# A change to a kernel

A Trainium2 kernel in raw Bass. Each change is traced through the code before it is run; then its result is given, and at the end why.

## The inputs

From the reference program:

~~~python
kernel_name = 'mk_vit_tower_postln_d1_tok_img768_r4_d856a1'
~~~

The reference program's inputs, by name, type and shape:

~~~text
x: float32 [16, 3, 96, 96]
L0_tok_pl_w: float32 [192, 3, 16, 16]
L0_tok_pl_b: float32 [192]
L0_tok_pl_dw: float32 [192, 1, 3, 3]
L0_tok_pl_pw: float32 [192, 192, 1, 1]
L0_tok_pl_pwb: float32 [192]
L0_tok_pg_w1: float32 [192, 768, 1, 1]
L0_tok_pg_b1: float32 [192]
L0_tok_pg_dw: float32 [192, 1, 3, 3]
L0_tok_pg_pw: float32 [192, 192, 1, 1]
L0_tok_pg_pwb: float32 [192]
L0_tok_pg_w2: float32 [192, 192, 1, 1]
L0_tok_pg_b2: float32 [192]
L0_tok_alpha: float32 [1, 192, 1, 1]
L0_tok_f1_dw: float32 [192, 1, 3, 3]
L0_tok_f1_pw: float32 [192, 192, 1, 1]
L0_tok_f1_pwb: float32 [192]
L0_tok_f2_dw: float32 [192, 1, 3, 3]
L0_tok_f2_pw: float32 [192, 192, 1, 1]
L0_tok_f2_pwb: float32 [192]
L0_tok_f3_dw: float32 [192, 1, 3, 3]
L0_tok_f3_pw: float32 [192, 192, 1, 1]
L0_tok_f3_pwb: float32 [192]
L0_tok_ln_g: float32 [192]
L0_tok_ln_b: float32 [192]
L0_tok_cls: float32 [1, 1, 192]
L0_attn_proj_w: float32 [192, 192]
L0_attn_proj_b: float32 [192]
L0_ffn_v_w: float32 [192]
L0_ffn_v_b: float32 []
L0_ffn_gate_w: float32 [192, 8]
L0_ffn_gate_b: float32 [8]
L0_ffn_w1: float32 [8, 192, 768]
L0_ffn_b1: float32 [8, 768]
L0_ffn_w2: float32 [8, 768, 192]
L0_ffn_b2: float32 [8, 192]
L0_ffn_out_w: float32 [2, 192]
L0_ffn_out_b: float32 [192]
L0_ffn_bk_scale: float32 [192]
~~~

## The kernel

This version passes the check below. Parts that the changes do not touch are left out, as marked.

~~~python
from contextlib import ExitStack
import numpy as np
import concourse.bass as bass
from concourse import mybir
F32 = mybir.dt.float32
F32R = mybir.dt.float32r
ALU = mybir.AluOpType
ACT = mybir.ActivationFunctionType
AX = mybir.AxisListType
P = 128
# ... lines 11 to 16 stand in the diff
KT = KP // P
TOK = NPX + B
HT = TOK // 2
NT = -(-TOK // P)
LAST = NPX - (NT - 1) * P
SEQ = G * G + 1
# ... lines 23 to 30 stand in the diff
for _name, _w in [("dw1", 27), ("dwf", 54), ("bias1", 3), ("bias2", 3), ("b_w2", 2), ("alpha", 2), ("fb", 6),
                  ("v_w", 2), ("bk", 2), ("out_b", 2), ("gate_w", 16), ("v_b", 1), ("b1", E * FK)]:
    V[_name] = _n
    _n += _w
NVEC = _n
def tower(nc, x, vec, rows, had, w1t, plw, pw, projw, cls, ident, pair, sel, w1, w2, b2, outw, out):
    with ExitStack() as ctx:
        def sb(name, shape, dt=F32):
            return ctx.enter_context(nc.sbuf_tensor(name, shape, dt))
        def sem(name):
            return ctx.enter_context(nc.semaphore(name))
        ps = ctx.enter_context(nc.psum_tensor("ps", [P, 8, 512], F32))
        psf = ps[:].rearrange("p k n -> p (k n)")
        vecs = sb("vecs", [P, NVEC])
# ... lines 45 to 47 left out
        x_s = sb("x_s", [P, KT, NPX])
        embed = sb("embed", [P, KT, 2 * D])
        pw_s = sb("pw_s", [P, 6, 2, D])
        proj_s = sb("proj_s", [P, 2, D])
        projb_s = sb("projb_s", [1, D])
        id_s = sb("id_s", [P, P])
# ... lines 54 to 56 left out
        conv = sb("conv", [P, 3, 3, NPX])
        act_a, act_b = conv[:, 0], conv[:, 1]
        loc = conv[:, 2]
        glob = sb("glob", [P, 2, NPX])
        gate = sb("gate", [P, 8])
# ... lines 62 to 68 left out
        zero = sb("zero", [P, P])
        ones = sb("ones", [1, P])
        attn = sb("attn", [P, D])
        xf = sb("xf", [P, 2, NT * P])
# ... lines 73 to 79 stand in the diff
        rk = sb("rk", [P, NT, E])
# ... lines 81 to 87 left out
        cb = conv[:].rearrange("p a t c -> p (a t c)")[:, 0:E * TOK].rearrange("p (e c) -> p e c", e=E)
        vw64 = sb("vw64", [P, 2, 64])
        w1raw = sb("w1raw", [P, 2, 2, F])
        w2raw = sb("w2raw", [P, 2, FK, D])
# ... lines 92 to 104 stand in the diff
        sw = sb("sw", [64, 2, 2])
        phi = sb("phi", [B, SEQ, 2])
# ... lines 107 to 120 stand in the diff
        gelu1 = sem("gelu1")
        dw_done = sem("dw_done")
        pw_mm = sem("pw_mm")
        pw_ev = sem("pw_ev")
        gates = sem("gates")
        mixed = sem("mixed")
        v_done = sem("v_done")
        a_done = sem("a_done")
        p_done = sem("p_done")
        zeroed = sem("zeroed")
        attn_mm = sem("attn_mm")
        tok_mm = sem("tok_mm")
        var_rdy = sem("var_rdy")
        rstd_rdy = sem("rstd_rdy")
        ht_rdy = sem("ht_rdy")
# ... lines 136 to 145 left out
        v_ev = sem("v_ev")
        vseq_rdy = sem("vseq_rdy")
# ... lines 148 to 155 stand in the diff
        hh_rdy = sem("hh_rdy")
        hl_rdy = sem("hl_rdy")
        l2_mm = sem("l2_mm")
        bk_w = sem("bk_w")
        bk_inv = sem("bk_inv")
        bk_rdy = sem("bk_rdy")
# ... lines 162 to 167 left out
        def vcol(name, i=0, rows=slice(0, P)):
            return vecs[rows, V[name] + i:V[name] + i + 1]
        A, LO, HI = slice(0, P), slice(0, DB), slice(DB, P)
        block = ctx.enter_context(nc.Block())
        def load_expert(q, e, slot):
            q.dma_start(w1raw[:, slot, 0, :], w1[e, 0:P, :]).then_inc(d_w[slot], 16)
            q.dma_start(w1raw[LO, slot, 1, :], w1[e, P:D, :]).then_inc(d_w[slot], 16)
            q.dma_start(w1raw[HI, slot, 1, :], w1[e, P:D, :]).then_inc(d_w[slot], 16)
            q.dma_start(w2raw[:, slot, :, :], w2[e]).then_inc(d_w[slot], 16)
# ... lines 177 to 193 stand in the diff
                n = P if t < NT - 1 else TOK - P * (NT - 1)
# ... lines 195 to 202 stand in the diff
                nc.gpsimd.tensor_tensor(sw[:, 1, :], ar[:, i, :], tr[:, i + 1, ::-1], ALU.mult).then_inc(p_done, 1)
                n += 2
                pool.wait_ge(p_done, n)
# ... lines 206 to 232 left out
            link(nc.gpsimd.tensor_scalar(ft[:], ft[:], 10.0, -10.0, ALU.min, ALU.max))
# ... lines 234 to 253 stand in the diff
                if n == 1:
                    spectral(pool)
        @block.scalar
# ... lines 257 to 264 stand in the diff
            act.dma_start(rowb[:], rows[0:1, 0:2 * D + E].to_broadcast([P, 2 * D + E])).then_inc(d_rows, 16)
            act.wait_ge(ow_zero, 1)
            for f in range(2):
                act.dma_start(ow[32 * f:32 * f + B, 0:D], outw[f:f + 1, :].to_broadcast([B, D])).then_inc(d_ffn, 16)
                act.dma_start(bkr[32 * f:32 * f + B, :],
                              rows[0:1, 2 * D + E:3 * D + E].to_broadcast([B, D])).then_inc(d_ffn, 16)
                act.dma_start(b2_s[E * f:E * f + E, 0:D], b2).then_inc(d_ffn, 16)
            act.wait_ge(d_vec, 16)
# ... lines 273 to 315 stand in the diff
            nc.scalar.copy(xf[LO, 1, :], psf[LO, 0:NT * P]).then_inc(xf_rdy, 1)
# ... lines 317 to 344 stand in the diff
            with act.Fori(0, E // 2 - 1) as i:
# ... lines 346 to 353 left out
        def _(dve):
            n = 0
            def own(ins):
                nonlocal n
                n += 1
                ins.then_inc(v_done, 1)
                return n
# ... lines 361 to 371 left out
            dve.wait_ge(a_done, 1)
            link(nc.vector.tensor_scalar(gate[:, 2:4], gate[:, 0:2], 1.0, 0.5, ALU.add, ALU.mult))
# ... lines 374 to 389 stand in the diff
                        else:
# ... lines 391 to 417 stand in the diff
                dve.wait_ge(v_done, n)
# ... lines 419 to 427 left out
            for t, r in px_tiles:
                own(nc.vector.tensor_scalar(zt[r, t, :], ps[r, t, 0:D], mv[r, t, 0:1], rstd[r, t:t + 1],
                                            ALU.subtract, ALU.mult))
            dve.wait_ge(v_done, n)
            dve.wait_ge(d_rows, 16)
            dve.wait_ge(a_done, 2)
            dve.wait_ge(d_cls, 16)
            own(nc.vector.tensor_tensor(rowb[:, D:2 * D], rowb[:, D:2 * D], attn[:], ALU.add))
            cr = slice(LAST, LAST + B)
            own(nc.vector.tensor_tensor(zt[cr, NT - 1, :], cls_s[cr, :], attn[cr, :], ALU.add))
# ... lines 438 to 456 left out
            nc.vector.tensor_tensor(xl[:], bank6, xh[:].bitcast(F32), ALU.subtract).then_inc(xs_rdy, 1)
            link(nc.vector.tensor_copy(xbh[:], bank0))
# ... lines 459 to 475 stand in the diff
            cand = lg[:].unsqueeze(2).to_broadcast([P, NT, E, E])
# ... lines 477 to 484 left out
            dve.wait_ge(v_done, n)
            own(nc.vector.tensor_reduce(rk[:], lgt[:], AX.X, ALU.add))
# ... lines 487 to 493 stand in the diff
                                                op0=ALU.is_lt, op1=ALU.mult))
            link(nc.vector.tensor_reduce(sc[:, 1, :], comb[:], AX.X, ALU.add))
            link(nc.vector.reciprocal(sc[:, 2, :], sc[:, 1, :]))
            link(nc.vector.tensor_tensor(comb[:], comb[:], sc[:, 2, :].unsqueeze(2).to_broadcast([P, NT, E]), ALU.mult))
# ... lines 498 to 504 stand in the diff
            dve.wait_ge(v_done, n)
# ... lines 506 to 520 stand in the diff
            nc.vector.tensor_copy(ar[:, :, 1], vseq[:]).then_inc(vseq_rdy, 1)
            nc.vector.tensor_scalar(ar[:, :, 0], vseq[:], -1.0, None, ALU.mult).then_inc(vseq_rdy, 1)
            dve.wait_ge(d_ffn, 96)
            for f in range(2):
                r = slice(32 * f, 32 * f + B)
                nc.vector.tensor_tensor(ow[r, 0:D], ow[r, 0:D], bkr[r, :], ALU.mult).then_inc(ow_rdy, 1)
            for e in range(1, E, 2):
                dve.wait_ge(cb_mm, e + 1)
# ... lines 529 to 552 stand in the diff
            nc.vector.reciprocal(wi[:, 5:6], wi[:, 4:5]).then_inc(bk_inv, 1)
            pair_of_experts(E // 2 - 1, True)
            dve.wait_ge(yt_mm, 1)
            for t, r in full[:-1] + [(q, slice(0, TOK - q * P))]:
                bank, off = t // 2, (t % 2) * D
# ... lines 558 to 561 left out
            for t, r in full:
                nc.vector.tensor_scalar(zt[r, t, :], zt[r, t, :], mv[r, t, 0:1], rstd[r, t:t + 1],
                                        ALU.subtract, ALU.mult).then_inc(fin_rdy, 1)
        @block.tensor
        def _(pe):
# ... lines 567 to 618 stand in the diff
                nc.tensor.transpose(ps[0:w, t, 0:P], act_b[:, 0, c], id_s[:])
                last = nc.tensor.transpose(ps[0:w, t, P:D], act_b[LO, 1, c], id_s[LO, 0:DB])
            last.then_inc(tok_mm, 1)
            for t in range(NT):
                pe.wait_ge(ht_rdy, 2 * t + 2)
                last = nc.tensor.transpose(psf[:, 6 * 512 + t * P:6 * 512 + (t + 1) * P], ht[:, t, 0:P], id_s[:])
            last.then_inc(xt_mm, 1)
            for t in range(NT):
                last = nc.tensor.transpose(psf[:, t * P:(t + 1) * P], ht[:, t, P:256], id_s[:])
# ... lines 628 to 642 left out
            def first_product(slot, k, hs):
                f = slice(k * P, (k + 1) * P)
                for h in range(2):
                    c = slice(h * HT, (h + 1) * HT)
                    o = ps[:, 2 * hs + h, 0:HT]
                    mm(o, w1h[:, slot, 0, f], xh[:, c], start=True, stop=False)
                    mm(o, w1h[:, slot, 0, f], xl[:, c], start=False, stop=False)
                    mm(o, w1l[:, slot, 0, f], xh[:, c], start=False, stop=False)
                    mm(o, w1h[:, slot, 1, f], xb[:, c], start=False, stop=False)
                    last = mm(o, w1l[LO, slot, 1, f], xb[LO, c], start=False, stop=True)
                return last
            def second_product(slot, k, r):
                for h in range(2):
                    c = slice(h * HT, (h + 1) * HT)
                    oa, ob = ps[:, 4 + h, 0:HT], ps[:, 6 + h, 0:HT]
                    mm(oa, w2s[:, slot, k, 0:P], hh[:, r, c], start=False, stop=False)
                    mm(oa, w2s[:, slot, k, 256:384], hh[:, r, c], start=False, stop=False)
                    mm(ob, w2s[:, slot, k, P:256], hh[:, r, c], start=False, stop=False)
                    mm(oa, w2s[:, slot, k, 0:P], hl[:, r, c], start=False, stop=False)
# ... lines 662 to 668 stand in the diff
            pe.wait_ge(comb_rdy, 1)
            for t in range(NT):
                last = nc.tensor.transpose(psf[0:2 * E, 6 * 512 + t * P:6 * 512 + (t + 1) * P], comb2f[:, t, :], id_s[:])
            last.then_inc(combt_mm, 1)
            pe.wait_ge(combt_rdy, 1)
            for e in range(E):
# ... lines 675 to 677 left out
                for h in range(2):
                    last = mm(ps[:, b + h, 0:HT], selr[:, e * P:(e + 1) * P], combt[:, h * HT:(h + 1) * HT],
# ... lines 680 to 684 left out
            for t in range(2):
# ... lines 686 to 709 stand in the diff
                mm(ps[:, 4 + h, 0:HT], ow[:, 0:P], gm[:, c], start=False, stop=True)
                last = mm(ps[:, 6 + h, 0:HT], ow[:, P:2 * P], gm[:, c], start=False, stop=True)
# ... lines 712 to 722 left out
    px = np.arange(256)[None, :]
# ... lines 724 to 729 left out
def kernel(**inputs):
# ... lines 731 to 757 left out
    put("out_b", parts(t["f_out_b"]))
# ... lines 759 to 766 stand in the diff
    pw = np.zeros((P, 6, 2, D), f32)
# ... lines 768 to 776 left out
    ident = np.eye(P, dtype=f32)
# ... lines 778 to 791 left out
    out = nc.dram_tensor("out_tokens", (TOK, D), F32, kind="ExternalOutput").ap()
# ... lines 793 to 797 stand in the diff
~~~

## The check

Each version is built for the chip and then run in the instruction-level simulator with its race detector on. The run must end, and the outputs must be finite and agree with the reference within bounds. A version can fail by a data race, a semaphore race, a deadlock, NaN or inf, wrong values, a read of memory that it has not written, or a refusal by the build. The simulator fills memory that was never written with NaN and refuses most reads of bytes that still belong to an earlier tile. The race detector takes semaphore waits and drains, with what follows from them, as order. Queue order serves between TensorE's matmuls and transposes, except in the row-tile case below; on another engine it does not order a compute instruction's write after an earlier compute instruction's read, whatever the distance. It also counts as data races, when nothing orders them, two engines on one PSUM bank and 32-partition quadrant, reads included; two matmuls from different row tiles of one tiling mode into one bank and quadrant; and two Pool instructions in which different Q7 cores both read or both write the same 16 partitions, the cores being counted from each operand's start partition. A wait on an engine's compute instruction covers its earlier compute instructions. Most reads of SBUF or PSUM bytes last written under another tensor's name are refused, padding included.

## Change 1, to the kernel above

~~~diff
--- before.py
+++ after.py
@@ -11,6 +11,7 @@
 B, CIN, PATCH, G = 16, 3, 16, 6
 NPX = G * G * B
 HPX = NPX // 2
+HB = B // 2
 D = 192
 DB = D - P
 KP = CIN * PATCH * PATCH
@@ -23,8 +24,10 @@
 E, F = 8, 768
 FK = F // P
 EPS = 1e-5
-LAG = 2
-RING = 3
+LAG = 4
+RING = 4
+PE_TAPS = [(-1, 0), (-1, -1), (-1, 1)]
+PE_HELPS = [(0, 1), (1, 0), (1, 1), (2, 0), (2, 1)]
 TAPS = [(0, 0)] + [(dy, dx) for dy in (-1, 0, 1) for dx in (-1, 0, 1) if (dy, dx) != (0, 0)]
 V = {}
 _n = 0
@@ -73,7 +76,6 @@
         xh = sb("xh", [P, TOK], F32R)
         xl = sb("xl", [P, TOK], F32R)
         xb = sb("xb", [P, TOK], F32R)
-        xbh = sb("xbh", [P, TOK], F32R)
         lg = sb("lg", [P, NT, E])
         lgt = sb("lgt", [P, NT, E, E])
         lge = sb("lge", [P, NT, E, E])
@@ -92,13 +94,15 @@
         w1h = sb("w1h", [P, 2, 2, F], F32R)
         w1l = sb("w1l", [P, 2, 2, F], F32R)
         w2s = sb("w2s", [P, 2, FK, 2 * D], F32R)
-        hg = sb("hg", [P, 2, TOK])
-        hw = sb("hw", [P, 2, TOK])
+        hgw = sb("hgw", [P, 4, TOK])
+        hg, hw = hgw[:, 0:2], hgw[:, 2:4]
+        diag = hgw[:].rearrange("p a c -> p (a c)")[:, 0:18 * P].rearrange("p (f t m k) -> p f t m k", f=3, t=2, m=3)
         hh = sb("hh", [P, RING, TOK], F32R)
         hl = sb("hl", [P, RING, TOK], F32R)
+        xbh = hh[:, RING - 1]
         b2_s = sb("b2_s", [2 * E, 2 * P])
         yt = x_s[:].rearrange("p k c -> p (k c)")[:, 0:2 * TOK].rearrange("p (t c) -> p t c", t=2)
-        vm = sb("vm", [64, TOK])
+        vm = x_s[:].rearrange("p k c -> p (k c)")[0:64, 3 * TOK:4 * TOK]
         vseq = sb("vseq", [64, SEQ])
         ar = sb("ar", [64, SEQ, 2])
         tr = sb("tr", [64, SEQ + 2, 2])
@@ -107,14 +111,17 @@
         zz = sb("zz", [B, 6, SEQ])
         wi = sb("wi", [B, 8])
         ft = sb("ft", [B, 2, SEQ])
-        gm = sb("gm", [48, TOK])
+        gm = x_s[:].rearrange("p k c -> p (k c)")[0:48, 2 * TOK:3 * TOK]
         ow = sb("ow", [48, 2 * P])
         bkr = sb("bkr", [48, D])
+        d_id = sem("ld_id")
         d_had, d_vec, d_plw, d_pw, d_misc, d_proj, d_ffn, d_cls, d_rows = [
             sem("ld_" + n) for n in ("had", "vec", "plw", "pw", "misc", "proj", "ffn", "cls", "rows")]
-        d_x = [sem(f"ld_x{k}") for k in range(KT)]
+        d_x = [sem(f"ld_x{k}") for k in range(4)]
         d_w = [sem("ld_w0"), sem("ld_w1")]
         d_out = sem("stored")
+        diag_rdy = sem("diag_rdy")
+        tap_mm = sem("tap_mm")
         had_mm = sem("had_mm")
         had_cp = sem("had_cp")
         emb_mm = sem("emb_mm")
@@ -148,8 +155,10 @@
         cb_mm = sem("cb_mm")
         cb_even = sem("cb_even")
         cb_odd = sem("cb_odd")
-        hi_rdy = sem("hi_rdy")
-        lo_rdy = sem("lo_rdy")
+        hi1 = sem("hi1")
+        hi2 = sem("hi2")
+        lo1 = sem("lo1")
+        lo2 = sem("lo2")
         l1_mm = sem("l1_mm")
         h_read = sem("h_read")
         hw_rdy = sem("hw_rdy")
@@ -177,17 +186,19 @@
         @block.sync
         def _(sp):
             sp.dma_start(had_s[:], had).then_inc(d_had, 16)
-            for k in range(KT):
-                sp.dma_start(x_s[:, k, :], x[k]).then_inc(d_x[k], 16)
+            sp.dma_start(embed[:, :, 0:D], plw).then_inc(d_plw, 16)
+            for g in range(2):
+                for kh in range(2):
+                    ks = slice(kh * KT // 2, (kh + 1) * KT // 2)
+                    sp.dma_start(x_s[:, ks, g * HPX:(g + 1) * HPX], x[g, :, ks, :]).then_inc(d_x[2 * g + kh], 16)
             sp.dma_start(pw_s[:], pw).then_inc(d_pw, 16)
-            sp.dma_start(id_s[:], ident).then_inc(d_misc, 16)
             sp.dma_start(pair_s[:], pair).then_inc(d_misc, 16)
             sp.dma_start(sel_s[:], sel).then_inc(d_misc, 16)
             load_expert(sp, 0, 0)
             load_expert(sp, 1, 1)
             for e in range(2, E):
-                sp.wait_ge(hi_rdy, 2 * (e - 1))
-                sp.wait_ge(lo_rdy, 3 * (e - 1))
+                sp.wait_ge(lo1, e - 1)
+                sp.wait_ge(lo2, 2 * (e - 1))
                 load_expert(sp, e, e % 2)
             for t in range(NT):
                 sp.wait_ge(fin_rdy, t + 1)
@@ -195,8 +206,10 @@
                 sp.dma_start(out[t * P:t * P + n, :], zt[0:n, t, :]).then_inc(d_out, 16)
             sp.wait_ge(d_out, 16 * NT)
         def spectral(pool):
-            n = 4
+            n = 3
             pool.wait_ge(vseq_rdy, 2)
+            nc.gpsimd.memset(gm, 0.0).then_inc(p_done, 1)
+            n += 1
             pool.wait_ge(p_done, n)
             for i in range(SEQ):
                 nc.gpsimd.tensor_tensor(sw[:, 0, :], tr[:, i, :], tr[:, i + 1, :], ALU.add).then_inc(p_done, 1)
@@ -234,20 +247,29 @@
             for f in range(2):
                 r = slice(32 * f, 32 * f + B)
                 mask = id_s[0:B, 0:B]
-                nc.gpsimd.tensor_tensor(gm[r, 0:NPX].rearrange("p (n b) -> p n b", b=B),
-                                        ft[:, f, 1:SEQ].unsqueeze(2).to_broadcast([B, SEQ - 1, B]),
-                                        mask.unsqueeze(1).to_broadcast([B, SEQ - 1, B]),
-                                        ALU.mult).then_inc(bk_rdy, 1)
+                for g in range(2):
+                    nc.gpsimd.tensor_tensor(
+                        gm[r, g * HPX:(g + 1) * HPX].rearrange("p (n b) -> p n b", b=HB),
+                        ft[:, f, 1:SEQ].unsqueeze(2).to_broadcast([B, SEQ - 1, HB]),
+                        mask[:, g * HB:(g + 1) * HB].unsqueeze(1).to_broadcast([B, SEQ - 1, HB]),
+                        ALU.mult).then_inc(bk_rdy, 1)
                 nc.gpsimd.tensor_tensor(gm[r, NPX:TOK], ft[:, f, 0:1].to_broadcast([B, B]), mask,
                                         ALU.mult).then_inc(bk_rdy, 1)
         @block.gpsimd
         def _(pool):
             nc.gpsimd.memset(neghalf[:], -0.5).then_inc(p_done, 1)
             nc.gpsimd.memset(tr[:], 0.0).then_inc(p_done, 1)
-            nc.gpsimd.memset(gm[:], 0.0).then_inc(p_done, 1)
             nc.gpsimd.memset(ow[:], 0.0).then_inc(ow_zero, 1)
-            pool.wait_ge(p_done, 3)
+            pool.wait_ge(p_done, 2)
             nc.gpsimd.memset(tr[:, 1:2, 0:1], 1.0).then_inc(p_done, 1)
+            pool.wait_ge(d_vec, 16)
+            pool.wait_ge(d_id, 16)
+            for f in range(3):
+                for t in range(2):
+                    for m, (dy, dx) in enumerate(PE_TAPS):
+                        tap = V["dwf"] + 18 * f + 9 * t + (dy + 1) * 3 + dx + 1
+                        nc.gpsimd.tensor_scalar(diag[:, f, t, m, :], id_s[:], vecs[:, tap:tap + 1], None,
+                                                ALU.mult).then_inc(diag_rdy, 1)
             for n in range(3):
                 pool.wait_ge(var_rdy, n + 1)
                 nc.gpsimd.tensor_tensor(rstd[:], var[:], neghalf[:], ALU.pow).then_inc(rstd_rdy, 1)
@@ -257,8 +279,7 @@
         def _(act):
             act.dma_start(w1t_s[:], w1t).then_inc(d_had, 16)
             act.dma_start(vecs[:], vec).then_inc(d_vec, 16)
-            for k in range(KT):
-                act.dma_start(embed[:, k, 0:D], plw[k]).then_inc(d_plw, 16)
+            act.dma_start(id_s[:], ident).then_inc(d_id, 16)
             act.dma_start(proj_s[:], projw[:, 0:2 * D].rearrange("p (t d) -> p t d", t=2)).then_inc(d_proj, 16)
             act.dma_start(projb_s[:], projw[0:1, 2 * D:3 * D]).then_inc(d_proj, 16)
             act.dma_start(cls_s[LAST:LAST + B, :], cls.to_broadcast([B, D])).then_inc(d_cls, 16)
@@ -273,43 +294,51 @@
             nc.scalar.activation(gate[:, 0:2], vecs[:, V["alpha"]:V["alpha"] + 2], ACT.Tanh).then_inc(a_done, 1)
             for pt in range(2):
                 act.wait_ge(had_mm, pt + 1)
-                b = 6 if pt == 0 else 4
+                b = 4 + 2 * pt
                 nc.scalar.copy(embed[:, pt:pt + 3:2, D:2 * D],
                                ps[:, b, 0:2 * D].rearrange("p (c n) -> p c n", c=2)).then_inc(had_cp, 1)
                 nc.scalar.copy(embed[:, 4 + pt, D:2 * D], ps[:, b + 1, 0:D]).then_inc(had_cp, 1)
-            act.wait_ge(emb_mm, 1)
-            for t in (1, 0, 2):
-                nc.scalar.activation(act_a[:, t, :].rearrange("p (h n) -> p h n", h=2), ps[:, 2 * t:2 * t + 2, 0:HPX],
-                                     ACT.Gelu, bias=vcol("bias1", t)).then_inc(gelu1, 1)
-            def evacuate(bank, dst, rows_, func, bias, scale=1.0):
-                nc.scalar.activation(dst.rearrange("p (h n) -> p h n", h=2), ps[rows_, bank:bank + 2, 0:HPX], func,
-                                     bias=bias, scale=scale).then_inc(pw_ev, 1)
-            act.wait_ge(pw_mm, 1)
-            evacuate(2, loc[:, 2, :], A, ACT.Gelu, vcol("bias2", 2))
-            evacuate(0, loc[HI, 1, :], HI, ACT.Gelu, vcol("bias2", 1, HI))
-            act.wait_ge(pw_mm, 2)
-            evacuate(6, loc[:, 0, :], A, ACT.Identity, vcol("bias2", 0))
-            evacuate(0, loc[LO, 1, :], LO, ACT.Identity, vcol("bias2", 1, LO))
-            act.wait_ge(gates, 1)
-            act.wait_ge(pw_mm, 3)
-            evacuate(4, glob[:, 0, :], A, ACT.Identity, gate[:, 6:7], gate[:, 2:3])
-            evacuate(6, glob[LO, 1, :], LO, ACT.Identity, gate[LO, 7:8], gate[LO, 3:4])
+            def px(g):
+                return slice(g * HPX, (g + 1) * HPX)
+            def embed_out(g):
+                for t in range(3):
+                    act.wait_ge(emb_mm, 3 * g + t + 1)
+                    nc.scalar.activation(act_a[:, t, px(g)], ps[:, 4 * g + t, 0:HPX], ACT.Gelu,
+                                         bias=vcol("bias1", t)).then_inc(gelu1, 1)
+            def evacuate(n, bank, dst, rows_, func, bias, scale=1.0):
+                act.wait_ge(pw_mm, n)
+                nc.scalar.activation(dst, ps[rows_, bank, 0:HPX], func, bias=bias, scale=scale).then_inc(pw_ev, 1)
+            def branches(g):
+                b, n = 4 * g, 6 * g
+                evacuate(n + 1, b + 2, loc[:, 2, px(g)], A, ACT.Gelu, vcol("bias2", 2))
+                evacuate(n + 2, b + 1, loc[HI, 1, px(g)], HI, ACT.Gelu, vcol("bias2", 1, HI))
+                evacuate(n + 3, b, loc[:, 0, px(g)], A, ACT.Identity, vcol("bias2", 0))
+                evacuate(n + 4, b + 1, loc[LO, 1, px(g)], LO, ACT.Identity, vcol("bias2", 1, LO))
+                if g == 0:
+                    act.wait_ge(gates, 1)
+                evacuate(n + 5, b + 2, glob[:, 0, px(g)], A, ACT.Identity, gate[:, 6:7], gate[:, 2:3])
+                evacuate(n + 6, b + 3, glob[LO, 1, px(g)], LO, ACT.Identity, gate[LO, 7:8], gate[LO, 3:4])
+            def fusion(f, g):
+                n, b = 12 + 4 * f + 2 * g, 4 * g
+                fn = ACT.Relu if f < 2 else ACT.Identity
+                evacuate(n + 1, b, act_b[:, 0, px(g)], A, fn, vcol("fb", 2 * f))
+                evacuate(n + 2, b + 1, act_b[LO, 1, px(g)], LO, fn, vcol("fb", 2 * f + 1, LO))
+            embed_out(0)
+            embed_out(1)
+            branches(0)
+            branches(1)
             for f in range(3):
-                b = 4 if f == 1 else 0
-                act.wait_ge(pw_mm, 4 + f)
-                fn = ACT.Relu if f < 2 else ACT.Identity
-                evacuate(b, act_b[:, 0, :], A, fn, vcol("fb", 2 * f))
-                evacuate(b + 2, act_b[LO, 1, :], LO, fn, vcol("fb", 2 * f + 1, LO))
+                for g in range(2):
+                    fusion(f, g)
             act.wait_ge(attn_mm, 1)
-            nc.scalar.copy(attn[:], ps[:, 5, 0:D]).then_inc(a_done, 1)
-            def split_hi(slot, part):
-                if part == 0:
-                    nc.scalar.copy(w1h[:, slot, :, :], w1raw[:, slot, :, :]).then_inc(hi_rdy, 1)
-                else:
-                    nc.scalar.copy(w2s[:, slot, :, 0:D], w2raw[:, slot, :, :]).then_inc(hi_rdy, 1)
+            nc.scalar.copy(attn[:], ps[:, 7, 0:D]).then_inc(a_done, 1)
+            def split_hi1(slot):
+                nc.scalar.copy(w1h[:, slot, :, :], w1raw[:, slot, :, :]).then_inc(hi1, 1)
+            def split_hi2(slot):
+                nc.scalar.copy(w2s[:, slot, :, 0:D], w2raw[:, slot, :, :]).then_inc(hi2, 1)
             act.wait_ge(d_w[0], 64)
-            split_hi(0, 0)
-            split_hi(0, 1)
+            split_hi1(0)
+            split_hi2(0)
             act.wait_ge(xt_mm, 1)
             nc.scalar.copy(xf[:, 0, :], psf[:, 6 * 512:6 * 512 + NT * P]).then_inc(xf_rdy, 1)
             act.wait_ge(xt_mm, 2)
@@ -317,28 +346,29 @@
             nc.scalar.sem_inc(h_read, 2)
             act.wait_ge(lg_max, 1)
             nc.scalar.activation(comb[:], lg[:], ACT.Exp).then_inc(lg_exp, 1)
-            def hidden(i, j, k):
-                s = i * 2 * FK + (j * FK + k)
-                sl = (j * FK + k)
-                act.wait_ge(l1_mm, s + 1)
+            def gelu(i, sl):
+                act.wait_ge(l1_mm, i * 2 * FK + (sl + 1))
                 nc.scalar.activation(hg[:, sl % 2, :].rearrange("p (h n) -> p h n", h=2),
                                      ps[:, 2 * (sl % 2):2 * (sl % 2) + 2, 0:HT], ACT.Gelu_apprx_tanh,
-                                     bias=vecs[:, bass.ds(i * 2 * FK + (V["b1"] + j * FK + k), 1)]
-                                     ).then_inc(h_read, 1)
-                act.wait_ge(hw_rdy, s + 1)
-                act.wait_ge(l2_mm, s + 1)
-                nc.scalar.copy(hh[:, sl % RING, :], hw[:, sl % 2, :]).then_inc(hh_rdy, 1)
+                                     bias=vecs[:, bass.ds(i * 2 * FK + (V["b1"] + sl), 1)]).then_inc(h_read, 1)
             def pair_of_experts(i, last):
-                for j in range(2):
-                    for k in range(FK):
-                        hidden(i, j, k)
-                        nxt = not (last and j == 1)
-                        if nxt and k in (1, 3):
-                            if k == 1:
-                                n_ld = (i + 1) * 64 if j == 0 else (i + 2) * 64
-                                act.wait_ge(d_w[1 - j], n_ld)
-                                act.wait_ge(l2_mm, i * 2 * FK + (j * FK + RING))
-                            split_hi(1 - j, k // 2)
+                for sl in range(2 * FK):
+                    j, k = divmod(sl, FK)
+                    s = i * 2 * FK + sl
+                    if not (last and sl == 2 * FK - 1):
+                        gelu(i, sl + 1)
+                    act.wait_ge(hw_rdy, s + 1)
+                    act.wait_ge(l2_mm, s + 1)
+                    nc.scalar.copy(hh[:, sl % RING, :], hw[:, sl % 2, :]).then_inc(hh_rdy, 1)
+                    if last and j == 1:
+                        continue
+                    if k == 0:
+                        act.wait_ge(d_w[1 - j], (i + 1 + j) * 64)
+                        split_hi1(1 - j)
+                    if k == 3:
+                        act.wait_ge(l2_mm, i * 2 * FK + (j * FK + RING))
+                        split_hi2(1 - j)
+            gelu(0, 0)
             for e in range(0, E, 2):
                 act.wait_ge(cb_mm, e + 1)
                 nc.scalar.copy(cb[:, e, :].rearrange("p (h n) -> p h n", h=2), ps[:, 4:6, 0:HT]).then_inc(cb_even, 1)
@@ -374,16 +404,17 @@
             link(nc.vector.tensor_scalar(gate[:, 0:2], gate[:, 2:4], -1.0, 1.0, ALU.mult, ALU.add))
             nc.vector.tensor_tensor(gate[:, 6:8], gate[:, 2:4], vecs[:, V["b_w2"]:V["b_w2"] + 2],
                                     ALU.mult).then_inc(gates, 1)
-            def depthwise(src, dst, taps, tiles):
+            def depthwise(src, dst, taps, tiles, g, help_at=None):
                 mark = {}
-                for m, (dy, dx) in enumerate(TAPS):
+                def rect(buf, rows_, t, dy, dx, sy, sx):
+                    y0, y1, x0, x1 = max(0, -dy), G - max(0, dy), max(0, -dx), G - max(0, dx)
+                    v = buf[rows_, t, g * HPX:(g + 1) * HPX].rearrange("p (y x) -> p y x", y=G)
+                    return v[:, y0 + sy:y1 + sy, (x0 + sx) * HB:(x1 + sx) * HB]
+                mine = [tp for tp in TAPS if help_at is None or tp not in PE_TAPS]
+                for m, (dy, dx) in enumerate(mine):
                     tap = (dy + 1) * 3 + dx + 1
-                    y0, y1, x0, x1 = max(0, -dy), G - max(0, dy), max(0, -dx), G - max(0, dx)
                     for t, rows_ in tiles:
-                        s3 = src[rows_, t, :].rearrange("p (y x) -> p y x", y=G)
-                        d3 = dst[rows_, t, :].rearrange("p (y x) -> p y x", y=G)
-                        o = d3[:, y0:y1, x0 * B:x1 * B]
-                        a = s3[:, y0 + dy:y1 + dy, (x0 + dx) * B:(x1 + dx) * B]
+                        o, a = rect(dst, rows_, t, dy, dx, 0, 0), rect(src, rows_, t, dy, dx, dy, dx)
                         w = vecs[rows_, taps + 9 * t + tap:taps + 9 * t + tap + 1]
                         if m == 0:
                             ins = nc.vector.tensor_scalar(o, a, w, None, ALU.mult)
@@ -391,27 +422,41 @@
                             dve.wait_ge(v_done, mark[t])
                             ins = nc.vector.scalar_tensor_tensor(out=o, in0=a, scalar=w, in1=o, op0=ALU.mult,
                                                                  op1=ALU.add)
-                        if m == len(TAPS) - 1:
+                        if help_at is None and m == len(mine) - 1:
                             ins.then_inc(dw_done, 1)
                         else:
                             mark[t] = own(ins)
-            dve.wait_ge(gelu1, 3)
-            depthwise(act_a, act_b, V["dw1"], [(2, A), (1, A), (0, A)])
-            dve.wait_ge(pw_ev, 6)
-            for t, rows_ in ((0, A), (1, LO)):
-                own(nc.vector.scalar_tensor_tensor(out=act_a[rows_, t, :], in0=loc[rows_, t, :],
-                                                   scalar=gate[rows_, t:t + 1], in1=glob[rows_, t, :],
-                                                   op0=ALU.mult, op1=ALU.add))
-            dve.wait_ge(v_done, n)
+                if help_at is not None:
+                    for t, rows_ in tiles:
+                        dve.wait_ge(tap_mm, help_at + t + 1)
+                        dve.wait_ge(v_done, mark[t])
+                        c = slice(g * HPX + G * HB, (g + 1) * HPX)
+                        nc.vector.tensor_tensor(dst[rows_, t, c], ps[rows_, 4 * g + 2 + t, G * HB:HPX],
+                                                dst[rows_, t, c], ALU.add).then_inc(dw_done, 1)
             two = [(0, A), (1, LO)]
-            depthwise(act_a, act_b, V["dwf"], two)
-            dve.wait_ge(pw_ev, 8)
-            depthwise(act_b, act_a, V["dwf"] + 18, two)
-            dve.wait_ge(pw_ev, 10)
-            for t, rows_ in two:
-                own(nc.vector.tensor_tensor(glob[rows_, t, :], act_b[rows_, t, :], loc[rows_, t, :], ALU.add))
-            dve.wait_ge(v_done, n)
-            depthwise(glob, act_a, V["dwf"] + 36, two)
+            for g in range(2):
+                dve.wait_ge(gelu1, 3 * g + 3)
+                depthwise(act_a, act_b, V["dw1"], [(2, A), (1, A), (0, A)], g)
+            for f in range(3):
+                for g in range(2):
+                    c = slice(g * HPX, (g + 1) * HPX)
+                    if f == 0:
+                        dve.wait_ge(pw_ev, 6 * g + 6)
+                        for t, rows_ in two:
+                            nc.vector.scalar_tensor_tensor(out=act_a[rows_, t, c], in0=loc[rows_, t, c],
+                                                           scalar=gate[rows_, t:t + 1], in1=glob[rows_, t, c],
+                                                           op0=ALU.mult, op1=ALU.add).then_inc(mixed, 1)
+                        dve.wait_ge(mixed, 2 * g + 2)
+                    else:
+                        dve.wait_ge(pw_ev, 12 + 4 * (f - 1) + 2 * g + 2)
+                    if f == 2:
+                        for t, rows_ in two:
+                            nc.vector.tensor_tensor(glob[rows_, t, c], act_b[rows_, t, c], loc[rows_, t, c],
+                                                    ALU.add).then_inc(mixed, 1)
+                        dve.wait_ge(mixed, 4 + 2 * g + 2)
+                    src, dst = [(act_a, act_b), (act_b, act_a), (glob, act_a)][f]
+                    depthwise(src, dst, V["dwf"] + 18 * f, two, g,
+                              2 * PE_HELPS.index((f, g)) if (f, g) in PE_HELPS else None)
             def norm_stats(src, tiles):
                 for t, rows_ in tiles:
                     own(nc.vector.bn_stats(stats[rows_, t, :], src(t, rows_)))
@@ -459,17 +504,18 @@
             own(nc.vector.tensor_copy(xb[LO, :], xbh[LO, :].bitcast(F32)))
             nc.vector.tensor_tensor(xb[HI, :], psf[HI, 0:TOK], xbh[HI, :].bitcast(F32),
                                     ALU.subtract).then_inc(xs_rdy, 1)
-            def split_lo(slot, part):
-                if part == 0:
-                    nc.vector.tensor_tensor(w1l[:, slot, :, :], w1raw[:, slot, :, :],
-                                            w1h[:, slot, :, :].bitcast(F32), ALU.subtract).then_inc(lo_rdy, 1)
-                else:
-                    a, o = (slice(P, D), slice(D, 256)) if part == 1 else (slice(0, P), slice(256, 2 * D))
-                    nc.vector.tensor_tensor(w2s[:, slot, :, o], w2raw[:, slot, :, a],
-                                            w2s[:, slot, :, a].bitcast(F32), ALU.subtract).then_inc(lo_rdy, 1)
-            dve.wait_ge(hi_rdy, 2)
-            for part in range(3):
-                split_lo(0, part)
+            def split_lo1(slot):
+                nc.vector.tensor_tensor(w1l[:, slot, :, :], w1raw[:, slot, :, :],
+                                        w1h[:, slot, :, :].bitcast(F32), ALU.subtract).then_inc(lo1, 1)
+            def split_lo2(slot, part):
+                a, o = ((slice(P, D), slice(D, 256)), (slice(0, P), slice(256, 2 * D)))[part]
+                nc.vector.tensor_tensor(w2s[:, slot, :, o], w2raw[:, slot, :, a],
+                                        w2s[:, slot, :, a].bitcast(F32), ALU.subtract).then_inc(lo2, 1)
+            dve.wait_ge(hi1, 1)
+            split_lo1(0)
+            dve.wait_ge(hi2, 1)
+            split_lo2(0, 0)
+            split_lo2(0, 1)
             dve.wait_ge(lg_mm, 1)
             link(nc.vector.tensor_tensor(lg[:], ps[:, 4, 0:NT * E].rearrange("p (t e) -> p t e", t=NT),
                                          rowb[:, 2 * D:2 * D + E].unsqueeze(1).to_broadcast([P, NT, E]), ALU.add))
@@ -487,7 +533,7 @@
             nc.vector.tensor_tensor(lg[:], lg[:], sc[:, 0, :].unsqueeze(2).to_broadcast([P, NT, E]),
                                     ALU.subtract).then_inc(lg_max, 1)
             dve.wait_ge(v_mm, 1)
-            nc.vector.tensor_copy(vm[:].rearrange("p (h n) -> p h n", h=2), ps[0:64, 2:4, 0:HT]).then_inc(v_ev, 1)
+            nc.vector.tensor_copy(vm.rearrange("p (h n) -> p h n", h=2), ps[0:64, 2:4, 0:HT]).then_inc(v_ev, 1)
             dve.wait_ge(v_done, n)
             dve.wait_ge(lg_exp, 1)
             link(nc.vector.scalar_tensor_tensor(out=comb[:], in0=rk[:], scalar=1.5, in1=comb[:],
@@ -498,7 +544,7 @@
             link(nc.vector.tensor_copy(comb2[:, :, 0:E], comb[:]))
             link(nc.vector.tensor_tensor(comb2[:, :, E:], comb[:], comb2[:, :, 0:E].bitcast(F32), ALU.subtract))
             nc.vector.tensor_copy(comb2f[:], comb2[:].bitcast(F32)).then_inc(comb_rdy, 1)
-            dve.wait_ge(d_misc, 48)
+            dve.wait_ge(d_misc, 32)
             link(nc.vector.tensor_copy(selr[:], sel_s[:]))
             dve.wait_ge(combt_mm, 1)
             own(nc.vector.tensor_copy(combtf[:], psf[0:2 * E, 6 * 512:6 * 512 + NT * P]))
@@ -506,15 +552,18 @@
             nc.vector.tensor_copy(combt[:], combtf[:]).then_inc(combt_rdy, 1)
             dve.wait_ge(v_ev, 1)
             for r, c0 in ((slice(0, 32), 0), (slice(32, 64), 32)):
-                own(nc.vector.tensor_tensor(vm[r, :].rearrange("p (n b) -> p n b", b=B),
-                                            vm[r, :].rearrange("p (n b) -> p n b", b=B),
-                                            id_s[r, c0:c0 + B].unsqueeze(1).to_broadcast([32, SEQ, B]), ALU.mult))
+                mask = id_s[r, c0:c0 + B]
+                own(nc.vector.tensor_tensor(vm[r, 0:NPX].rearrange("p (g n b) -> p g n b", g=2, b=HB),
+                                            vm[r, 0:NPX].rearrange("p (g n b) -> p g n b", g=2, b=HB),
+                                            mask.rearrange("p (g b) -> p g b", g=2).unsqueeze(2)
+                                            .to_broadcast([32, 2, SEQ - 1, HB]), ALU.mult))
+                own(nc.vector.tensor_tensor(vm[r, NPX:TOK], vm[r, NPX:TOK], mask, ALU.mult))
             dve.wait_ge(v_done, n)
-            v3 = vm[:].rearrange("p (n b) -> p n b", b=B)
-            own(nc.vector.tensor_reduce(vseq[0:32, 1:SEQ], v3[0:32, 0:SEQ - 1, :], AX.X, ALU.add))
-            own(nc.vector.tensor_reduce(vseq[0:32, 0:1], v3[0:32, SEQ - 1:SEQ, :], AX.X, ALU.add))
-            own(nc.vector.tensor_reduce(vseq[32:64, SEQ - 2::-1], v3[32:64, 0:SEQ - 1, :], AX.X, ALU.add))
-            own(nc.vector.tensor_reduce(vseq[32:64, SEQ - 1:SEQ], v3[32:64, SEQ - 1:SEQ, :], AX.X, ALU.add))
+            v4 = vm[:, 0:NPX].rearrange("p (g n b) -> p n g b", g=2, b=HB)
+            own(nc.vector.tensor_reduce(vseq[0:32, 1:SEQ], v4[0:32], AX.XY, ALU.add))
+            own(nc.vector.tensor_reduce(vseq[0:32, 0:1], vm[0:32, NPX:TOK], AX.X, ALU.add))
+            own(nc.vector.tensor_reduce(vseq[32:64, SEQ - 2::-1], v4[32:64], AX.XY, ALU.add))
+            own(nc.vector.tensor_reduce(vseq[32:64, SEQ - 1:SEQ], vm[32:64, NPX:TOK], AX.X, ALU.add))
             dve.wait_ge(v_done, n)
             link(nc.vector.tensor_scalar(vseq[:], vseq[:], vcol("v_b", 0, slice(0, 64)), 3.0, ALU.add, ALU.min))
             link(nc.vector.tensor_scalar(vseq[:], vseq[:], -3.0, -2.0, ALU.max, ALU.add))
@@ -529,24 +578,30 @@
                 nc.vector.tensor_copy(cb[:, e, :].rearrange("p (h n) -> p h n", h=2), ps[:, 6:8, 0:HT]).then_inc(cb_odd, 1)
             dve.wait_ge(cb_odd, E // 2)
             dve.wait_ge(cb_even, E // 2)
-            def hidden(i, j, k):
-                s = i * 2 * FK + (j * FK + k)
-                sl = j * FK + k
-                dve.wait_ge(h_read, s + 3)
-                nc.vector.tensor_tensor(hw[:, sl % 2, :], hg[:, sl % 2, :], cb[:, bass.ds(i * 2 + j, 1), :],
+            def routed(i, sl):
+                dve.wait_ge(h_read, i * 2 * FK + (sl + 3))
+                nc.vector.tensor_tensor(hw[:, sl % 2, :], hg[:, sl % 2, :], cb[:, bass.ds(i * 2 + sl // FK, 1), :],
                                         ALU.mult).then_inc(hw_rdy, 1)
-                dve.wait_ge(hw_rdy, s + 1)
-                dve.wait_ge(hh_rdy, s + 1)
-                nc.vector.tensor_tensor(hl[:, sl % RING, :], hw[:, sl % 2, :], hh[:, sl % RING, :].bitcast(F32),
-                                        ALU.subtract).then_inc(hl_rdy, 1)
             def pair_of_experts(i, last):
-                for j in range(2):
-                    for k in range(FK):
-                        hidden(i, j, k)
-                        if not (last and j == 1) and k in (2, 4, 5):
-                            part = {2: 0, 4: 1, 5: 2}[k]
-                            dve.wait_ge(hi_rdy, i * 4 + (2 * (j + 1) + (1 if part == 0 else 2)))
-                            split_lo(1 - j, part)
+                for sl in range(2 * FK):
+                    j, k = divmod(sl, FK)
+                    s = i * 2 * FK + sl
+                    if not (last and sl == 2 * FK - 1):
+                        routed(i, sl + 1)
+                    dve.wait_ge(hh_rdy, s + 1)
+                    nc.vector.tensor_tensor(hl[:, sl % RING, :], hw[:, sl % 2, :], hh[:, sl % RING, :].bitcast(F32),
+                                            ALU.subtract).then_inc(hl_rdy, 1)
+                    if last and j == 1:
+                        continue
+                    if k == 1:
+                        dve.wait_ge(hi1, i * 2 + (j + 2))
+                        split_lo1(1 - j)
+                    if k == 4:
+                        dve.wait_ge(hi2, i * 2 + (j + 2))
+                        split_lo2(1 - j, 0)
+                    if k == 5:
+                        split_lo2(1 - j, 1)
+            routed(0, 0)
             with dve.Fori(0, E // 2 - 1) as i:
                 pair_of_experts(i, False)
             dve.wait_ge(bk_w, 1)
@@ -567,52 +622,82 @@
             mm = nc.tensor.matmul
             pe.wait_ge(d_had, 32)
             for pt in range(2):
-                b = 6 if pt == 0 else 4
+                b = 4 + 2 * pt
                 for bank, cs in ((b, slice(0, 2 * D)), (b + 1, slice(2 * D, 3 * D))):
                     for k in range(2):
                         last = mm(ps[:, bank, 0:cs.stop - cs.start], had_s[:, k, pt * P:(pt + 1) * P],
                                   w1t_s[:, k, cs], start=(k == 0), stop=(k == 1))
                 last.then_inc(had_mm, 1)
-            pe.wait_ge(had_cp, 4)
-            pe.wait_ge(d_plw, 16 * KT)
-            for k in range(KT):
-                pe.wait_ge(d_x[k], 16)
+            def embed_half(g):
                 for m in range(3):
-                    for h in range(2):
-                        last = mm(ps[:, 2 * m + h, 0:HPX], embed[:, k, m * P:(m + 1) * P],
-                                  x_s[:, k, h * HPX:(h + 1) * HPX], start=(k == 0), stop=(k == KT - 1))
-            last.then_inc(emb_mm, 1)
-            def pointwise(conv, src, bank, kb, ka_tile, kb_tile, m, orows):
-                for h in range(2):
-                    c = slice(h * HPX, (h + 1) * HPX)
-                    mm(ps[orows, bank + h, 0:HPX], pw_s[:, conv, 0, m], src[:, ka_tile, c], start=True, stop=False)
-                    last = mm(ps[orows, bank + h, 0:HPX], pw_s[kb, conv, 1, m], src[kb, kb_tile, c],
-                              start=False, stop=True)
-                return last
+                    for k in range(KT):
+                        if m == 0:
+                            pe.wait_ge(d_x[2 * g + k // (KT // 2)], 16)
+                        if m == 1 and k == 0 and g == 0:
+                            pe.wait_ge(had_cp, 4)
+                        last = mm(ps[:, 4 * g + m, 0:HPX], embed[:, k, m * P:(m + 1) * P],
+                                  x_s[:, k, g * HPX:(g + 1) * HPX], start=(k == 0), stop=(k == KT - 1))
+                    last.then_inc(emb_mm, 1)
+            def pointwise(conv_, src, g, bank, kb, ka_tile, m, orows):
+                c = slice(g * HPX, (g + 1) * HPX)
+                mm(ps[orows, bank, 0:HPX], pw_s[:, conv_, 0, m], src[:, ka_tile, c], start=True, stop=False)
+                mm(ps[orows, bank, 0:HPX], pw_s[kb, conv_, 1, m], src[kb, 1, c],
+                   start=False, stop=True).then_inc(pw_mm, 1)
             MA, MB = slice(0, P), slice(P, D)
+            def branches(g):
+                b = 4 * g
+                pe.wait_ge(dw_done, 3 * g + 3)
+                pointwise(1, act_b, g, b + 2, HI, 2, MA, A)
+                pointwise(1, act_b, g, b + 1, HI, 2, MB, HI)
+                pointwise(0, act_b, g, b, LO, 0, MA, A)
+                pointwise(0, act_b, g, b + 1, LO, 0, MB, LO)
+                pe.wait_ge(pw_ev, 6 * g + 2)
+                pointwise(2, loc, g, b + 2, HI, 2, MA, A)
+                pointwise(2, loc, g, b + 3, HI, 2, MB, LO)
+            def fusion(f, g):
+                b = 4 * g
+                src = act_b if f == 0 else act_a
+                pe.wait_ge(dw_done, 6 + 4 * f + 2 * g + 2)
+                pointwise(3 + f, src, g, b, LO, 0, MA, A)
+                pointwise(3 + f, src, g, b + 1, LO, 0, MB, LO)
+            def taps(f, g):
+                if f == 0:
+                    pe.wait_ge(mixed, 2 * g + 2)
+                elif f == 1:
+                    pe.wait_ge(pw_ev, 12 + 2 * g + 2)
+                else:
+                    pe.wait_ge(mixed, 4 + 2 * g + 2)
+                pe.wait_ge(diag_rdy, 6 * (f + 1))
+                src = (act_a, act_b, glob)[f]
+                for t, rows_ in ((0, A), (1, LO)):
+                    v = src[rows_, t, g * HPX:(g + 1) * HPX].rearrange("p (y x) -> p y x", y=G)
+                    o = ps[rows_, 4 * g + 2 + t, 0:HPX].rearrange("p (y x) -> p y x", y=G)
+                    kk = rows_.stop
+                    for m, (dy, dx) in enumerate(PE_TAPS):
+                        x0, x1 = max(0, -dx), G - max(0, dx)
+                        last = mm(o[:, 1:G, x0 * HB:x1 * HB], diag[rows_, f, t, m, 0:kk],
+                                  v[:, 0:G - 1, (x0 + dx) * HB:(x1 + dx) * HB],
+                                  start=(m == 0), stop=(m == len(PE_TAPS) - 1))
+                    last.then_inc(tap_mm, 1)
+            pe.wait_ge(d_plw, 16)
+            embed_half(0)
+            embed_half(1)
             pe.wait_ge(d_pw, 16)
-            pe.wait_ge(dw_done, 3)
-            pointwise(1, act_b, 2, HI, 2, 1, MA, A)
-            pointwise(1, act_b, 0, HI, 2, 1, MB, HI).then_inc(pw_mm, 1)
-            pointwise(0, act_b, 6, LO, 0, 1, MA, A)
-            pointwise(0, act_b, 0, LO, 0, 1, MB, LO).then_inc(pw_mm, 1)
-            pe.wait_ge(pw_ev, 4)
-            pointwise(2, loc, 4, HI, 2, 1, MA, A)
-            pointwise(2, loc, 6, HI, 2, 1, MB, LO).then_inc(pw_mm, 1)
+            branches(0)
+            branches(1)
             for f in range(3):
-                b = 4 if f == 1 else 0
-                src = act_b if f == 0 else act_a
-                pe.wait_ge(dw_done, 3 + 2 * (f + 1))
-                pointwise(3 + f, src, b, LO, 0, 1, MA, A)
-                pointwise(3 + f, src, b + 2, LO, 0, 1, MB, LO).then_inc(pw_mm, 1)
-            pe.wait_ge(d_proj, 32)
-            pe.wait_ge(zeroed, 3)
-            pe.wait_ge(pw_ev, 10)
-            mm(ps[:, 5, 0:D], zero[:], proj_s[:, 0, :], start=True, stop=False)
-            mm(ps[:, 5, 0:D], zero[LO, :], proj_s[LO, 1, :], start=False, stop=False)
-            mm(ps[:, 5, 0:D], ones[:], projb_s[:], start=False, stop=True).then_inc(attn_mm, 1)
-            pe.wait_ge(d_misc, 48)
-            pe.wait_ge(pw_ev, 12)
+                for g in range(2):
+                    if (f, g) in PE_HELPS:
+                        taps(f, g)
+                    fusion(f, g)
+                    if (f, g) == (1, 1):
+                        pe.wait_ge(d_proj, 32)
+                        pe.wait_ge(zeroed, 3)
+                        mm(ps[:, 7, 0:D], zero[:], proj_s[:, 0, :], start=True, stop=False)
+                        mm(ps[:, 7, 0:D], zero[LO, :], proj_s[LO, 1, :], start=False, stop=False)
+                        mm(ps[:, 7, 0:D], ones[:], projb_s[:], start=False, stop=True).then_inc(attn_mm, 1)
+            pe.wait_ge(d_misc, 32)
+            pe.wait_ge(pw_ev, 24)
             for t in range(NT):
                 c = slice(t * P, min((t + 1) * P, NPX))
                 w = c.stop - c.start
@@ -662,7 +747,7 @@
                     last = mm(ps[LO, 6 + h, 0:HT], w2s[:, slot, k, P:D], hl[:, r, c], start=False, stop=False)
                 return last
             pe.wait_ge(xs_rdy, 2)
-            pe.wait_ge(lo_rdy, 3)
+            pe.wait_ge(lo1, 1)
             first_product(0, 0, 0).then_inc(l1_mm, 1)
             pe.wait_ge(v_ev, 1)
             first_product(0, 1, 1).then_inc(l1_mm, 1)
@@ -686,24 +771,28 @@
                 for h in range(2):
                     mm(ps[:, 4 + 2 * t + h, 0:HT], b2_s[:, t * P:(t + 1) * P], combtf[:, h * HT:(h + 1) * HT],
                        start=True, stop=False)
-            def pair_of_experts(i, last_pair):
-                for j in range(2):
-                    for k in range(FK):
-                        s = i * 2 * FK + (j * FK + k)
-                        sl = j * FK + k
-                        pe.wait_ge(hl_rdy, s + 1)
-                        second_product(j, k, sl % RING).then_inc(l2_mm, 1)
-                        if last_pair and sl + LAG >= 2 * FK:
-                            continue
-                        k1, slot = (k + LAG) % FK, j if k + LAG < FK else 1 - j
-                        if k1 == 0:
-                            pe.wait_ge(lo_rdy, i * 6 + 3 * (j + 2))
-                        pe.wait_ge(h_read, s + (LAG + 1))
-                        first_product(slot, k1, sl % 2).then_inc(l1_mm, 1)
+            for s in range(2, LAG):
+                pe.wait_ge(h_read, s + 1)
+                first_product(0, s, s % 2).then_inc(l1_mm, 1)
+            def pair_of_experts(i, last):
+                for sl in range(2 * FK):
+                    j, k = divmod(sl, FK)
+                    s = i * 2 * FK + sl
+                    if k == 0:
+                        pe.wait_ge(lo2, i * 4 + 2 * (j + 1))
+                    pe.wait_ge(hl_rdy, s + 1)
+                    second_product(j, k, sl % RING).then_inc(l2_mm, 1)
+                    if last and sl + LAG >= 2 * FK:
+                        continue
+                    j1, k1 = divmod(sl + LAG, FK)
+                    if k1 == 0:
+                        pe.wait_ge(lo1, i * 2 + (j1 + 1))
+                    pe.wait_ge(h_read, s + (LAG + 1))
+                    first_product(j1 % 2, k1, sl % 2).then_inc(l1_mm, 1)
             with pe.Fori(0, E // 2 - 1) as i:
                 pair_of_experts(i, False)
             pair_of_experts(E // 2 - 1, True)
-            pe.wait_ge(bk_rdy, 4)
+            pe.wait_ge(bk_rdy, 6)
             pe.wait_ge(ow_rdy, 2)
             for h in range(2):
                 c = slice(h * HT, (h + 1) * HT)
@@ -759,8 +848,9 @@
     put("gate_w", parts(t["f_gate_w"]))
     put("v_b", np.broadcast_to(t["f_v_b"].reshape(1, 1), (P, 1)))
     put("b1", t["f_b1"].reshape(E, FK, P).transpose(2, 0, 1))
-    x = t["x"].reshape(B, CIN, G, PATCH, G, PATCH).transpose(1, 3, 5, 2, 4, 0).reshape(KT, P, NPX)
-    plw = t["pl_w"].reshape(D, KP).T.reshape(KT, P, D)
+    x = t["x"].reshape(2, HB, CIN, G, PATCH, G, PATCH).transpose(0, 2, 4, 6, 3, 5, 1)
+    x = x.reshape(2, KT, P, HPX).transpose(0, 2, 1, 3)
+    plw = t["pl_w"].reshape(D, KP).T.reshape(KT, P, D).transpose(1, 0, 2)
     w1t = t["pg_w1"].reshape(D, 256, CIN)
     w1t = np.concatenate([w1t[P:], w1t[:P]]).transpose(1, 2, 0).reshape(2, P, CIN * D).transpose(1, 0, 2)
     had = haar_matrix().reshape(2, P, 256).transpose(1, 0, 2)
@@ -793,5 +883,5 @@
     tower(nc, out=out, **args)
     r = run_bass_kernel_spmd(nc, [{"in_" + k: v for k, v in arrays.items()}], core_ids=[0])
     got = np.asarray(r.results[0]["out_tokens"])
-    px = got[:NPX].reshape(G * G, B, D).transpose(1, 0, 2)
+    px = got[:NPX].reshape(2, G * G, HB, D).transpose(0, 2, 1, 3).reshape(B, G * G, D)
     return np.concatenate([got[NPX:][:, None], px], axis=1)
~~~

### Trace

1. Inventory, in diff order.
- Constants: HB=8, LAG 2→4, RING 3→4, PE_TAPS, PE_HELPS.
- Buffers: xbh becomes hh slot 3. hg, hw and diag share hgw. vm and gm move into x_s.
- Semaphores: d_id, diag_rdy, tap_mm, hi1/hi2, lo1/lo2 are new, and d_x shrinks to 4.
- sync: loads by half, and expert loads wait on lo1/lo2.
- Pool: the gm memset moves into spectral, diag is built, and the gm products are split by half.
- ACT: PSUM evacuation per half g, attn copied from bank 7, gelu runs one step ahead.
- DVE: depthwise per half with a PSUM add, split_lo1/2, vm masks by half, routed runs one step ahead.
- PE: halves in banks 4g.., taps, attn moved to bank 7, LAG prologue.
- Host: x, plw and the output are reordered.

2. Sizes. KT=6, NPX=576, TOK=592. x_s holds 3456 words per partition. yt takes 0:1184, gm 1184:1776, vm 1776:2368, so all fit and are disjoint. diag needs 18*128=2304 words of hgw's 4*592=2368. It fits.

3. Do the embed products read embed too early? m=0 reads columns 0:128, which come only from plw, and `pe.wait_ge(d_plw, 16)` covers that. m=1 for g=0 waits `had_cp, 4`, which also frees banks 4 to 7 before embed_half(1). Closed.

4. Counts in the middle section. Each branches(g) has six pointwise increments, so pw_mm and pw_ev reach 12 after g=1. The fusions add 2 each, to 24, matching `pe.wait_ge(pw_ev, 24)`. dw_done is 3 per half, then 2 per fusion: PE waits 6+4f+2g+2, which is 8 for f=0,g=0 and 18 for f=2,g=1. These match.

5. Tap counts. `2 * PE_HELPS.index((f, g))` gives 0,2,4,6,8 and PE issues the helps in the same order, two increments each. Outputs are rows y=1..5, columns 48:288, and the dx=0 tap comes first with start=True and covers them all. DVE adds exactly `G * HB:HPX`. diag_rdy reaches 18, with 6 per f. Closed.

6. Is diag overwritten while PE reads it? hg is first written by gelu after `l1_mm`, and those matmuls follow all taps on PE. hw is written after h_read. Both are ordered.

7. Bank 7 around attn. After fusion(1,1), PE writes `mm(ps[:, 7, 0:D], ones[:], projb_s[:], ...)` and increments attn_mm. (2,1) is in PE_HELPS. taps(2,1) with t=1 writes `ps[rows_, 4 * g + 2 + t, 0:HPX]`, which is bank 4+2+1=7, rows 0:64, columns 48:288.
ACT copies `ps[:, 7, 0:D]` only after its loop over every fusion, so after pw_mm 24, and fusion(2,1) follows taps(2,1) on PE. The copy therefore gets tap sums in rows 0:64, columns 48:192. DVE then adds that attn into rowb.
The order is fully fixed, so this is no race: the numbers are finite and wrong. The cls rows are 64:80 and escape, but the rowb rows 0:64 do not.

8. Is that overwritten bank a conflict between engines? ACT reads bank 7 after `wait_ge(pw_mm, 24)`, which is after the taps. DVE's tap add on bank 7 precedes dw_done 18, which PE awaits before the fusion. Ordered.

9. Expert pipeline, PSUM side. h_read starts at 2. first_product(s+4) waits h_read s+5, meaning gelu(s+2) is done, and that gelu emptied the same pair of banks. The prologue s=2,3 waits 3 and 4, meaning gelu(0) and gelu(1). Good.

10. Ring. 12%4=0, so slots repeat across pairs. ACT waits `l2_mm, s+1`. The starting offset of l2_mm is in left-out lines, and the wait at j*FK+RING implies that it is RING. No judgement rests on it.

11. hg reuse. gelu(s+1) overwrites the slot that routed(s-1) read, and ACT waited `hw_rdy, s` in the trip before. Ordered.

12. hw reuse. At trip s DVE issues routed(s+1), which writes hw[(s+1)%2]. The earlier readers of that slot are ACT's hh copy (s-1) and DVE's own hl(s-1). The first is covered by `dve.wait_ge(hh_rdy, s+1)` of the trip before. What covers the second?
DVE order: routed(s), wait hh_rdy s, hl(s-1), wait h_read s+4, routed(s+1). Nothing waits on hl_rdy in DVE.

13. Could h_read s+4 imply hl(s-1)? It means gelu(s+1). ACT before that had waited hw_rdy s, whose DVE instruction routed(s-1) comes before hl(s-1). gelu(s+1) also waits l1_mm s+2, the product s+1. On PE that product follows second_product(s-3), which needed hl_rdy s-2, so only hl(s-3).
Numbers for s=1: hl(0) reads hw[0], then DVE waits h_read 5 = gelu(2). gelu(2) needs product 2, a prologue product that needs only gelu(0). hl(0) is outside the chain, and routed(2) writes hw[0].
For a middle trip, s=6: gelu(7) implies hl(3), not hl(5).
Last trips: s=46 has hl(45) against routed(47), with the same gap. split_lo adds waits on hi1/hi2 only, and ACT's path to those does not include hl(s-1).

14. Did the old order close this? With LAG=2, hw(s) waited gelu(s), which needed product s, issued after `hl_rdy` s-1, that is hl(s-2), the reader of the same slot. LAG=4 removes that chain. The check's rule is explicit: queue order on DVE does not order a write after an earlier read. The Trainium skill's Vector engine page likewise warns that the DRAIN after a DVE op does not make a dependency between neighbours safe, though it speaks of a read after a write.

15. The removed `dve.wait_ge(hw_rdy, s+1)`: hl(s) reads hw(s), and hh_rdy s+1 comes from an ACT copy that waited hw_rdy s+1. Closed.

16. xbh in hh slot 3: the first hh write there is s=3. It waits hw_rdy 4, a DVE increment issued after all the xb work. Closed.

17. w1l and w2s reuse. split_lo1 for the next expert comes after trip k=1. The last first_product of the old expert in that slot is product 5 of the preceding expert. hh_rdy at trip k=1 needs gelu of k=2 first, in ACT's order, so that product has passed. ACT's split_hi1 at k=0 has gelu(sl+1) before it, again a later product. Ordered.

18. Weighing. Two faults stand. The hw overwrite by routed(s+1) is unordered with hl(s-1) on every schedule, and the detector would report it during the run. The attn overwrite in bank 7 is certain too, but shows only when outputs are compared. The race should be met first, with wrong values as the alternative.

Verdict before the run: it fails with a data race (chance of passing: 4 in 100).

### Result

The version failed with a data race.

~~~text
RaceCondition: Single-core race (core 0)
WRITE(conv) without proper synchronization with prior op READ(conv) which is PE instruction #71, but this WRITE is only synchronized with PE instructions through #70.
Prior Instruction I-1494 :  PE Matmult out=[dt.float32@ps_set+512:[[4096, 64], [1, 288]]] in=[dt.float32@conv_set+1728:[[5184, 128], [1, 288]], dt.float32@pw_s_set+1280:[[2304, 128], [1, 64]]] start_tensor_calc=True stop_tensor_calc=False tile_size=(128, 64) tile_position=(0, 0) 
Current Instruction I-441 : ACT Activation wait:S[pw_mm]>=13 out=[dt.float32@conv_set+1728:[[5184, 128], [1, 288]]] in=[dt.float32@ps_set:[[4096, 128], [1, 288]], dt.float32@vecs_set+91:[[168, 128], [1, 1]], 1, 0] func=ActivationFunctionType.Relu  update:S[pw_ev]++1
~~~

## Trying a fix

The message names an ACT Relu write to conv at 1728, which is act_b tile 0, half 0, released by pw_mm 13. The unprotected read is PE #71, 64 output columns into bank 1: the second pointwise of fusion(0,0). Both pointwise calls read act_b tile 0, but each now increments pw_mm itself, so 13 covers only the first. The ACT line `evacuate(n + 1, b, act_b[:, 0, px(g)], ...)` set it off; it must wait n + 2 before overwriting the shared source. For f of 1 and 2 the source is act_a. Two further faults need closing. Per steps 12 to 14, routed(s+1) overwrites hw without ordering after hl(s-1); a DVE wait on hl_rdy supplies it. Per step 7, taps(2,1) overwrites attn in bank 7, so the product belongs after fusion(2,1).

~~~diff
--- before.py
+++ after.py
@@ -322,5 +322,5 @@
                 n, b = 12 + 4 * f + 2 * g, 4 * g
                 fn = ACT.Relu if f < 2 else ACT.Identity
-                evacuate(n + 1, b, act_b[:, 0, px(g)], A, fn, vcol("fb", 2 * f))
+                evacuate(n + 2, b, act_b[:, 0, px(g)], A, fn, vcol("fb", 2 * f))
                 evacuate(n + 2, b + 1, act_b[LO, 1, px(g)], LO, fn, vcol("fb", 2 * f + 1, LO))
             embed_out(0)
@@ -588,4 +588,5 @@
                     s = i * 2 * FK + sl
                     if not (last and sl == 2 * FK - 1):
+                        dve.wait_ge(hl_rdy, s)
                         routed(i, sl + 1)
                     dve.wait_ge(hh_rdy, s + 1)
@@ -691,5 +692,5 @@
                         taps(f, g)
                     fusion(f, g)
-                    if (f, g) == (1, 1):
+                    if (f, g) == (2, 1):
                         pe.wait_ge(d_proj, 32)
                         pe.wait_ge(zeroed, 3)
~~~

Count n + 2 covers both readers of act_b. PE reaches it without needing the first evacuation, so no cycle forms. At trip s, hl_rdy s is exactly hl(s-1), already issued by DVE; at the first trip it is zero. Moving attn leaves bank 7 untouched until ACT copies it, since the later ht transposes follow a_done 2. The remaining risk is a further fault in half-wise or left-out code, chiefly the l2_mm offset. Chance of passing: 80 in 100.

The patched version passed the check.

The run confirms that the three hunks together pass; the patched version was not run on a chip, and neither the hw wait nor the move of attn was tested alone. The patch cures the act_b fault. It gives up ACT's overlap of the first evacuation with the second pointwise, needed at f=0 but not at f=1 and 2; waiting there only for f=0 would keep more. That the ht transposes follow a_done 2 rests partly on left-out lines.

## Why change 1 failed

The deciding rule, that a wait on an engine's compute instruction covers that instruction and the engine's earlier compute instructions but not its later ones, comes from the check and the message. Before the change f=0 was also in place, but only the second call carried the increment, and ACT waited for it before either evacuation. A chip is exposed too: the Trainium skill's architecture overview calls unsynchronised access to the same memory by independent engines a real hazard. Actual corruption there is not run.

The trace in hindsight. The forecast before the run was right, but by a wrong cause. Step 12 decided it with the hw overwrite, while the message reports ACT overwriting act_b under a PE read. Step 4 recounted pw_mm correctly (12, then 24) but never asked what the increment after 12 leaves unfinished.

Step 18 is false: "Two faults stand". The act_b race is another, and it comes earlier than the race that "should be met first".

The hw gap of steps 12 to 14 recounts correctly from the printed waits, though no run shows it alone; the patched version closes it with `dve.wait_ge(hl_rdy, s)`. The bank 7 overwrite of step 7 also stands in the failing version's code, and the patched version removes it by placing attn after fusion(2,1). Its effect is not run. Step 10 rested on left-out lines.

To carry over. When one completion increment for a group of matmuls is split into one per output, list every operand that the later matmuls still read, and check that no evacuation released by an earlier increment writes any of them in place.
